# A change to a kernel

A Trainium2 kernel in raw Bass. Each change is traced through the code before it is run; then its result is given, and at the end why.

## The inputs

The reference program's inputs, by name, type and shape:

~~~text
x: float32 [8, 256, 128]
ctx_1024: float32 [8, 64, 128]
mask_BxS2_bk0: bool [8, 64]
L0_xattn_Wq: float32 [128, 128]
L0_xattn_bq: float32 [128]
L0_xattn_Wk: float32 [128, 128]
L0_xattn_bk: float32 [128]
L0_xattn_Wv: float32 [128, 128]
L0_xattn_bv: float32 [128]
L0_xattn_Wo: float32 [128, 128]
L0_xattn_bo: float32 [128]
L0_ffn_gate_w: float32 [128, 8]
L0_ffn_c_fc: float32 [8, 128, 512]
L0_ffn_fc_bias: float32 [8, 1, 512]
L0_ffn_c_proj: float32 [8, 512, 128]
L0_ffn_proj_bias: float32 [8, 1, 128]
L1_xattn_Wq: float32 [1024, 128]
L1_xattn_bq: float32 [1024]
L1_xattn_Wk: float32 [1024, 128]
L1_xattn_bk: float32 [1024]
L1_xattn_Wv: float32 [1024, 128]
L1_xattn_bv: float32 [1024]
L1_xattn_Wo: float32 [128, 1024]
L1_xattn_bo: float32 [128]
L1_ffn_Wq: float32 [128, 128]
L1_ffn_Wk: float32 [128, 128]
L1_ffn_Wv: float32 [128, 128]
L1_ffn_Wo: float32 [128, 128]
L1_ffn_bo: float32 [128]
L1_ffn_Wr: float32 [128, 8]
L1_ffn_We1: float32 [8, 128, 512]
L1_ffn_be1: float32 [8, 512]
L1_ffn_We2: float32 [8, 512, 128]
L1_ffn_be2: float32 [8, 128]
L1_ffn_ln1_g: float32 [128]
L1_ffn_ln1_b: float32 [128]
L1_ffn_ln2_g: float32 [128]
L1_ffn_ln2_b: float32 [128]
L2_xattn_Wq: float32 [128, 128]
L2_xattn_bq: float32 [128]
L2_xattn_Wkv: float32 [128, 256]
L2_xattn_bkv: float32 [256]
L2_xattn_Wout: float32 [128, 128]
L2_xattn_bout: float32 [128]
L2_ffn_gate_w: float32 [8, 128]
L2_ffn_ln_w: float32 [128]
L2_ffn_ln_b: float32 [128]
L2_ffn_fc1s: float32 [8, 512, 128]
L2_ffn_b1s: float32 [8, 512]
L2_ffn_fc2s: float32 [8, 128, 512]
L2_ffn_b2s: float32 [8, 128]
L3_xattn_fm_w: float32 [8, 8]
L3_xattn_fm_b: float32 [8]
L3_xattn_fc_w: float32 [128, 256]
L3_xattn_fc_b: float32 [128]
L3_ffn_weight: float32 [128, 128]
L3_ffn_alpha: float32 [1]
L3_ffn_bias: float32 [128]
~~~

## The kernel

This version passes the check below. Parts that the changes do not touch are left out, as marked.

~~~python
from contextlib import ExitStack
import numpy as np
import concourse.bass as bass
from concourse import mybir
F32 = mybir.dt.float32
F32R = mybir.dt.float32r
I32 = mybir.dt.int32
BF16 = mybir.dt.bfloat16
ALU = mybir.AluOpType
ACT = mybir.ActivationFunctionType
X_AXIS = mybir.AxisListType.X
B, TQ, D = 8, 256, 128
N = B * TQ
NT = N // 128
TK = 64
H, HD = 16, 8
C = H // 2
HD1 = 64
E, F = 8, 512
# ... lines 20 to 22 left out
def wait(eng, sem, value):
    if isinstance(value, int) and value <= 0:
        return
    eng.wait_ge(sem, value)
# ... lines 27 to 94 left out
def build(nc, t):
    cols = packs()
    with ExitStack() as ctx:
        def sb(name, shape, dt=F32):
            return ctx.enter_context(nc.sbuf_tensor(name, shape, dt))
        def sem(name):
            return ctx.enter_context(nc.semaphore(name))
        ps = ctx.enter_context(nc.psum_tensor("ps", [128, 8, 512], F32))
        cw = sb("cw", [128, cols.width])
        x = sb("x", [128, NT, D])
        xn = sb("xn", [128, NT, D])
# ... lines 106 to 119 left out
        xs = sb("xs", [128, 2, 2, D])
# ... lines 121 to 133 left out
        class AttnSignals:
            def __init__(self):
# ... lines 136 to 145 left out
                self.raw_done = sem("attn_raw_done")
# ... lines 147 to 159 left out
                self.y_done = sem("attn_y_done")
        class MoeSignals:
            def __init__(self):
                self.logits = sem("moe_logits")
# ... lines 164 to 169 left out
        class RowSignals:
            def __init__(self):
# ... lines 172 to 184 left out
                self.y_done = sem("row_y_done")
# ... lines 186 to 188 left out
        class ChoiceSignals:
            def __init__(self):
# ... lines 191 to 198 left out
                self.biased = sem("choice_biased")
                self.added = [sem("choice_added0"), sem("choice_added1")]
                self.back = [sem(f"choice_back{k}") for k in range(4)]
        class WideSignals:
            def __init__(self):
# ... lines 204 to 228 left out
                self.y_done = sem("wide_y_done")
        class SelfSignals:
            def __init__(self):
                self.ones = sem("self_ones")
                self.qk_raw = sem("self_qk_raw")
                self.raw_done = sem("self_raw_done")
# ... lines 235 to 250 left out
                self.y_done = sem("self_y_done")
# ... lines 252 to 264 left out
        rstd_done, xn_done, xT_raw = sem("ln_rstd_done"), sem("ln_xn_done"), sem("ln_xT_raw")
        ln_xT_done, ln_x_done, ln_saved = sem("ln_xT_done"), sem("ln_x_done"), sem("ln_saved")
        ln_scaled, ln_shift = sem("ln_scaled"), sem("ln_shift")
        shift = sb("shift", [128, 2, 2])
        class Norm:
# ... lines 270 to 281 left out
            def dve_stats(self, v, b, u):
                v.wait_ge(in_x, 16)
                wait(v, rstd_done, self.n0 + b)
                v.sem_inc(passed, 1)
                made = [marked(v.bn_stats(stats[:, u, k, :], self.tile(2 * b + k))) for k in range(2)]
                for k in range(2):
                    v.wait_ge(chain, made[k])
                    v.sem_inc(passed, 1)
                    v.bn_aggr(mv[:, u, k, :], stats[:, u, k, :]).then_inc(aggr_done, 1)
            def pool_rstd(self, g, b, u):
                g.wait_ge(aggr_done, 2 * (self.n0 + b) + 2)
                g.sem_inc(passed_pool, 1)
                g.tensor_scalar(rstd[:, u, :], mv[:, u, :, 1], self.eps, None, ALU.add).then_inc(eps_done, 1)
                g.wait_ge(eps_done, self.n0 + b + 1)
                g.tensor_tensor(rstd[:, u, :], rstd[:, u, :], K("minus_half"), ALU.pow).then_inc(rstd_done, 1)
            def pool_shift(self, g, b, u):
                g.wait_ge(rstd_done, self.n0 + b + 1)
                g.tensor_tensor(shift[:, u, :], mv[:, u, :, 0], rstd[:, u, :], ALU.mult).then_inc(ln_shift, 1)
                g.wait_ge(ln_shift, 2 * (self.f0 + b) + 1)
                g.tensor_scalar(shift[:, u, :], shift[:, u, :], -1.0, None, ALU.mult).then_inc(ln_shift, 1)
            def act_apply(self, a, b, u):
                wait(a, xT_raw, self.n0 + b)
                a.wait_ge(ln_shift, 2 * (self.f0 + b) + 2)
                for k in range(2):
                    ins = a.activation(xs[:, u, k, :], self.tile(2 * b + k), ACT.Identity, bias=shift[:, u, k:k + 1], scale=rstd[:, u, k:k + 1])
                ins.then_inc(xn_done, 1)
            def dve_apply(self, v, b, u):
                wait(v, xT_raw, self.n0 + b)
                v.wait_ge(rstd_done, self.n0 + b + 1)
                for k in range(2):
                    ins = v.scalar_tensor_tensor(xs[:, u, k, :], self.tile(2 * b + k), mv[:, u, k, 0:1],
                                                 rstd[:, u, k:k + 1].to_broadcast([128, D]), ALU.subtract, ALU.mult)
                if self.affine is None:
                    ins.then_inc(xn_done, 1)
                    return
                ins.then_inc(ln_scaled, 1)
                g, c = (K(n).unsqueeze(1).to_broadcast([128, 2, D]) for n in self.affine)
                v.wait_ge(ln_scaled, 2 * (self.a0 + b) + 1)
                v.tensor_tensor(xs[:, u, :, :], xs[:, u, :, :], g, ALU.mult).then_inc(ln_scaled, 1)
                v.wait_ge(ln_scaled, 2 * (self.a0 + b) + 2)
                out = xs[:, u, :, :] if self.rows is None else self.rows[:, bass.ds(2 * b, 2), :]
                v.tensor_tensor(out, xs[:, u, :, :], c, ALU.add).then_inc(xn_done, 1)
            def pe_transpose(self, p, b, u, bank):
                p.wait_ge(xn_done, self.n0 + b + 1)
                for k in range(2):
                    ins = p.transpose(bank[:, 128 * k:128 * k + 128], xs[:, u, k, :], ident)
                ins.then_inc(xT_raw, 1)
            def act_xT(self, a, b, u, bank):
                a.wait_ge(xT_raw, self.n0 + b + 1)
                a.activation(xnT[:, bass.ds(b * TQ, TQ)], bank, ACT.Copy).then_inc(ln_xT_done, 1)
            def pool_save(self, g, b, u):
                g.wait_ge(xn_done, self.n0 + b + 1)
                g.tensor_copy(self.keep[:, bass.ds(2 * b, 2), :], xs[:, u, :, :]).then_inc(ln_saved, 1)
        class PreSignals:
            def __init__(self):
                self.aggr_done = sem("pre_aggr_done")
                self.rstd_done = sem("pre_rstd_done")
                self.xn_done = sem("pre_xn_done")
                self.xT_raw = sem("pre_xT_raw")
# ... lines 341 to 347 stand in the diff
            def __init__(self, order, after=(), landed=None, more=None):
                self.n0, self.s, self.after, self.landed, self.more = B * order, pre_signals, after, landed, more
            def dve_stats(self, v, b):
                s, u = self.s, b % 2
                if b == 0:
                    for sm, value in self.after:
                        v.wait_ge(sm, value)
                if self.landed is not None:
                    sm, value = self.landed[b]
                    v.wait_ge(sm, value)
# ... lines 358 to 364 stand in the diff
                    v.wait_ge(chain, made[k])
                    v.sem_inc(passed, 1)
                    v.bn_aggr(pre_mv[:, u, k, :], pre_stats[:, u, k, :]).then_inc(s.aggr_done, 1)
            def pool_rstd(self, g, b):
# ... lines 369 to 384 stand in the diff
                p.wait_ge(s.xn_done, self.n0 + b + 1)
                for k in range(2):
                    ins = p.transpose(PRE_XT[:, 128 * k:128 * k + 128], pre_xs[:, b % 2, k, :], ident)
                ins.then_inc(s.xT_raw, 1)
            def act_xT(self, a, b):
                s = self.s
                a.wait_ge(s.xT_raw, self.n0 + b + 1)
                a.activation(xnT[:, TQ * b:TQ * b + TQ], PRE_XT, ACT.Copy).then_inc(s.xT_done, 1)
# ... lines 393 to 396 left out
        keys_r = sb("keys_r", [128, H, TQ], F32R)
        queries_r = sb("queries_r", [128, 2, 2, 4, TQ], F32R)
# ... lines 399 to 404 left out
        class XAttn:
            def __init__(self, layer, order, pre, ln, pe_after=(), sync_after=None, pool_after=()):
                self.pe_after, self.pool_after = pe_after, pool_after
                self.sync_after = pe_after if sync_after is None else sync_after
                parts = 2 if layer == 3 else 1
                self.L, self.parts, self.pre, self.ln = layer, parts, pre, ln
                self.n0 = B * order
                self.m0, self.q0 = B * order, order
# ... lines 413 to 444 left out
            def act_prepare(self, a):
                s, P = self.s, self.parts
                for part in range(P):
                    if part > 0:
                        a.wait_ge(s.k_split, self.q0 + part)
                    for t_ in range(4):
# ... lines 451 to 454 left out
                        elif part == 0:
                            ins = a.activation(dst, ps[:, 2 + t_, :], ACT.Exp, bias=K("fmb"))
                        else:
                            ins = a.activation(dst, ps[:, 2 + t_, :], ACT.Exp, bias=nfmb[:, 0:1], scale=-1.0)
                    ins.then_inc(s.k_done, 1)
                if P == 2:
                    a.wait_ge(s.v_raw, self.q0 + 1)
                    a.wait_ge(s.v_zero, self.q0 + 1)
                    for j in range(2):
                        for b0 in (0, 4):
                            for sg in range(2):
                                ins = a.activation(self.v_place(j, b0, sg), self.v_raw(j, b0), ACT.Exp, scale=1.0 - 2.0 * sg)
# ... lines 467 to 486 left out
                    ins.then_inc(s.v_done, 1)
            def pool_prepare(self, g):
                for sm, value in self.pool_after:
# ... lines 490 to 496 stand in the diff
                p.wait_ge(s.v_done, self.q0 + 1)
                p.wait_ge(s.k_split, self.q0 + P)
                def body(i, u, has):
                    w = 1 - u
                    if has(1):
                        b = i - 1
                        n = self.n0 + b
                        p.wait_ge(s.q_split, self.m0 + b + 1)
                        p.wait_ge(s.kb_done, self.m0 + P * b + P)
                        wait(p, s.mT_done, n)
                        wait(p, s.on_done, 2 * (self.m0 + b - 1))
# ... lines 508 to 517 left out
                    for r in range(2):
                        if has(0):
                            wait(p, s.raw_done, 2 * (self.m0 + i) + r)
                            if r == 0:
                                wait(p, ln_x_done, self.ln.r0 + i - 2)
                                p.wait_ge(self.pre.s.xT_done, self.pre.n0 + i + 1)
# ... lines 524 to 527 left out
                        if has(2) and r < P:
                            b = i - 2
                            if r == 0:
                                p.wait_ge(s.p_done, 2 * (self.n0 + b) + 2)
                                wait(p, s.on_done, 2 * (self.m0 + b))
                            wait(p, s.acc_out, self.m0 + P * b + r)
# ... lines 534 to 543 left out
                    if has(2):
                        b = i - 2
                        p.wait_ge(s.acc_out, self.m0 + P * b + P)
                        for k in range(2):
# ... lines 548 to 562 stand in the diff
                            if g == 0:
                                p.wait_ge(s.mT_done, n + 1)
                            wait(p, s.p_done, 2 * n - 1 + g)
                            for c in range(4 * g, 4 * g + 4):
# ... lines 567 to 570 left out
                                ins = p.matmul(out, sel_r[:, c, :], nmaxT[:, w, :], start=False, stop=True)
                            ins.then_inc(s.s_done, 1)
                        if has(2) and g == 0:
                            p.wait_ge(s.on_done, 2 * (self.m0 + b) + 2)
# ... lines 575 to 582 stand in the diff
                            wait(p, s.oT_done, self.m0 + P * b + g)
                            for k in range(2):
                                ins = p.transpose(ps[:, 7, 128 * k:128 * k + 128], on[:, k, g, :], ident)
                            ins.then_inc(s.oT_raw, 1)
                    if has(2):
                        p.wait_ge(s.oT_done, self.m0 + P * b + P)
# ... lines 589 to 593 left out
                        ins.then_inc(s.y_done, 1)
                self.rounds(body)
            def act(self, a):
                s, P = self.s, self.parts
                def body(i, u, has):
                    w = 1 - u
                    for r in range(2):
                        if has(0):
                            if r == 0:
                                wait(a, s.q_split, self.m0 + i)
                            a.wait_ge(s.q_raw, 2 * (self.m0 + i) + r + 1)
                            if P == 1:
                                for k in range(2):
                                    ins = a.activation(q_raw[:, 512 * r + 256 * k:512 * r + 256 * k + 256], ps[:, 7, 256 * k:256 * k + 256],
                                                       ACT.Identity, bias=K(f"bq{self.L}")[:, 2 * r + k:2 * r + k + 1])
                            else:
                                a.activation(q_raw[:, 512 * r:512 * r + 512], ps[:, 7, :], ACT.Exp, bias=K("fmb"))
                                ins = a.activation(q_raw[:, 1024 + 512 * r:1536 + 512 * r], ps[:, 7, :], ACT.Exp, bias=nfmb[:, 0:1], scale=-1.0)
                            ins.then_inc(s.raw_done, 1)
                        if has(2) and r < P:
                            b = i - 2
                            if r == 0:
                                wait(a, s.o_done, 2 * (self.m0 + b))
                            a.wait_ge(s.pv_done, self.m0 + P * b + r + 1)
                            a.activation(acc[:, 512 * r:512 * r + 512], ps[:, 6, :], ACT.Copy).then_inc(s.acc_out, 1)
                    if has(1):
                        n = self.n0 + i - 1
                        a.wait_ge(s.mT_raw, n + 1)
# ... lines 622 to 629 stand in the diff
                            wait(a, s.pv_done, self.m0 + P * (i - 2))
                            a.activation(pT[:, w, 4 * g:4 * g + 4, :].rearrange("p c q -> p (c q)"),
                                         S4[g].rearrange("p a n -> p (a n)"), ACT.Exp, scale=self.scale).then_inc(s.p_done, 1)
                        if has(2) and g < P:
# ... lines 634 to 639 stand in the diff
                def body(i, u, has):
                    w = 1 - u
                    if has(1):
                        n = self.n0 + i - 1
                        for k in range(2):
# ... lines 645 to 652 stand in the diff
                        m = self.m0 + i
                        v.wait_ge(s.raw_done, 2 * m + 2)
                        wait(v, s.q_split, m)
                        upper_made = marked(v.tensor_scalar(q_upper[:, 0:1024 * P].bitcast(I32), q_raw[:, 0:1024 * P].bitcast(I32), -4096,
                                                            K("split_sign")[:, 0:1].bitcast(I32), ALU.bitwise_and, ALU.bitwise_xor))
                    if has(2):
                        b = i - 2
                        m = self.m0 + b
                        for k in range(2):
                            v.wait_ge(s.o_done, 2 * m + k + 1)
                            wait(v, s.oT_raw, self.m0 + P * b)
# ... lines 664 to 666 left out
                            for part in range(P):
                                ins = v.tensor_tensor(
                                    on[:, k, part, :].rearrange("p (c j d) -> p c j d", c=C, j=2),
                                    o[:, :, 0:16 * P].rearrange("p c (j s d) -> p c j s d", j=2, s=P)[:, :, :, part, :],
                                    sums.unsqueeze(3).to_broadcast([128, C, 2, HD]), ALU.mult)
# ... lines 672 to 676 left out
                                               K("split_all")[:, 0:1], q_upper[:, 0:1024 * P], ALU.mult, ALU.add).then_inc(s.q_split, 1)
                    if has(2):
                        v.wait_ge(s.y_done, self.n0 + b + 1)
                        tiles = x[:, bass.ds(2 * b, 2), :]
# ... lines 681 to 688 stand in the diff
                def body(i, u, has):
                    if has(0):
                        if isinstance(i, int) and i == 0:
                            g.wait_ge(s.k_split, self.q0 + P)
                            g.wait_ge(s.v_done, self.q0 + 1)
                        wait(g, s.s_done, 2 * (self.n0 + i) - 2)
                        for part in range(P):
# ... lines 696 to 707 stand in the diff
        identr = sb("identr", [128, 128], F32R)
        identr_done = sem("identr_done")
        beta_dram = nc.dram_tensor("beta_rows", (B, C, 128), F32).ap()
# ... lines 711 to 723 left out
        small = sb("small", [128, 32])
        owner_f, owner = sb("owner_f", [1, 2 * N // 128 + E]), sb("owner", [1, 2 * N // 128 + E], I32)
        pos_back = sb("pos_back", [128, 2 * NT], I32)
# ... lines 727 to 730 left out
        rc = {n: sb(f"rc_{n}", [128, NT]) for n in ("m1", "m2", "idx", "e2", "den", "p1", "p2")}
        thr = sb("thr", [128, 1], I32)
        step4, cand4 = sb("step4", [128, 4], I32), sb("cand4", [128, 4], I32)
        cnt = sb("cnt", [128, 2])
        cnt3 = sb("cnt3", [128, 3], BF16)
        same_bf = sb("same_bf", [128, 128], BF16)
        idx = sb("idx", [128, 2 * N // 128 + E], I32)
# ... lines 738 to 742 left out
        class Moe:
# ... lines 744 to 747 left out
            def pe_logits(self, p):
                p.wait_ge(ln_xT_done, self.before.t0 + B)
                for t_ in range(NT):
                    ins = p.matmul(ps[:, 0, E * t_:E * t_ + E], xnT[:, 128 * t_:128 * t_ + 128], K(f"gate{self.L}"), start=True, stop=True)
                ins.then_inc(self.s.logits, 1)
# ... lines 753 to 756 left out
            def probs(self, v):
                s = self.s
                after = lambda ins: v.wait_ge(s.chain, self.link(ins))
                v.wait_ge(s.logits, self.L + 1)
                lg = tiles8(ps[:, 0, 0:128])
                after(v.tensor_reduce(rc["m1"][:, :], lg, X_AXIS, ALU.max))
                v.tensor_tensor(rt["val"][:, :, :], lg, bc(rc["m1"]), ALU.subtract).then_inc(s.logits_read, 1)
                v.wait_ge(s.exp_out, self.r0 + 1)
# ... lines 765 to 768 left out
            def act_probs(self, a):
                a.wait_ge(self.s.logits_read, self.r0 + 1)
                a.activation(rt["tmp"][:, :, :], rt["val"][:, :, :], ACT.Exp).then_inc(self.s.exp_out, 1)
            def top2(self, v):
# ... lines 773 to 784 left out
                v.tensor_tensor(rc["p2"][:, :], rc["m2"][:, :], rc["m1"][:, :], ALU.subtract).then_inc(s.logits_read, 1)
            def dve_logits(self, v):
                v.wait_ge(self.s.logits, self.L + 1)
# ... lines 788 to 790 left out
            def act_pair(self, a, n):
                a.wait_ge(self.s.logits_read, self.r0 + n)
                a.activation(rc["e2"][:, :], rc["p2"][:, :], ACT.Exp).then_inc(self.s.exp_out, 1)
            def pair_probs(self, v, n):
                after = lambda ins: v.wait_ge(self.s.chain, self.link(ins))
                v.wait_ge(self.s.exp_out, self.r0 + n)
# ... lines 797 to 828 left out
        BLOCKS = [E * CAP0 // 128, 2 * N // 128 + E]
        row_signals = RowSignals()
# ... lines 831 to 837 left out
        class Experts:
# ... lines 839 to 849 left out
            def dve_positions(self, v):
# ... lines 851 to 894 left out
                for q in range(4):
                    at = 8 * q
                    v.tensor_tensor(lane[:, at:at + 8, :], pos_lo[:, at:at + 8].unsqueeze(2).to_broadcast([128, 8, 128]),
                                    K("iota").bitcast(I32).unsqueeze(1).to_broadcast([128, 8, 128]), ALU.is_equal).then_inc(self.s.lanes_done, 1)
# ... lines 899 to 907 left out
            def sync_rows(self, sp):
                rows = self.rows.rearrange("(t p) n -> p t n", p=128)
                for b in range(B):
                    sp.wait_ge(ln_saved, self.norm.k0 + b + 1)
                    sp.dma_start(rows[:, 2 * b:2 * b + 2, :], self.norm.keep[:, 2 * b:2 * b + 2, :]).then_inc(self.s.rows_out, 16)
            def sync_first(self, sp):
                sp.wait_ge(self.moe.s.logits, self.L + 1)
# ... lines 915 to 920 left out
            def sync(self, sp):
                s, per = self.s, CAP0 // 128
                results = self.results.rearrange("(b p) n -> p b n", p=128)
                for b in range(self.n):
                    sp.wait_ge(s.y_done, self.n0 + b + 1)
# ... lines 926 to 954 left out
            def pe_transpose(self, p, b):
                s = self.s
                slot, count = self.ring(b)
                p.wait_ge(s.row_in[slot], count)
                if b >= 2:
                    p.wait_ge(s.t_done, self.n0 + b - 1)
                p.transpose(ps[:, b % 2, 0:128], tok_x[:, slot, :], ident).then_inc(s.t_raw, 1)
# ... lines 962 to 977 left out
            def pe_fc2(self, p, b):
# ... lines 979 to 983 left out
                if b >= 2:
                    p.wait_ge(s.y_done, self.n0 + b - 1)
# ... lines 986 to 1002 left out
            def act(self, a):
                s = self.s
                for b in range(self.n):
# ... lines 1006 to 1008 left out
                    for c in range(FC):
                        ins = a.activation(tok_h[:, b % 2, c, :], ps[:, 2 + b % 2, 128 * c:128 * c + 128], self.gelu,
                                           bias=self.slot(b).bias1[:, c:c + 1])
# ... lines 1012 to 1018 left out
            def dve_pick(self, v, b):
                s = self.s
                if b >= 3:
                    v.wait_ge(s.y_done, self.n0 + b - 2)
# ... lines 1023 to 1040 left out
            def dve_result(self, v, b):
# ... lines 1042 to 1047 left out
                v.tensor_tensor(tok_y[:, b % 4, :], ps[:, 4 + b % 2, 0:128], self.slot(b).bias2, ALU.add).then_inc(s.y_done, 1)
# ... lines 1049 to 1056 left out
        class Choice:
# ... lines 1058 to 1071 left out
            def sync_first(self, sp):
                sp.wait_ge(self.moe.logits, 3)
                for e in range(6):
                    self.sync_weights(sp, e)
            def sync_zeros(self, sp):
                s = self.s
                sp.wait_ge(s.base_done, 1)
                sp.dma_start(sums1_dram.rearrange("(t p) n -> p t n", p=128), xn[:, :, :]).then_inc(s.sums_out, 16)
            def pool_zeros(self, g):
                g.memset(xn[:, :, :], 0.0).then_inc(self.s.base_done, 1)
            def sync_rows(self, sp):
# ... lines 1083 to 1087 left out
                for b in range(B):
                    sp.wait_ge(xn_done, self.inner.n0 + b + 1)
# ... lines 1090 to 1093 left out
            def sync_rest(self, sp):
                s = self.s
                sums = sums_dram.rearrange("(t p) n -> p t n", p=128)
                for e in range(6, E):
                    sp.wait_ge(self.r.fc2_done, self.n0 + e - 5)
                    sp.wait_ge(s.biased, e - 5)
# ... lines 1100 to 1103 left out
                for k in range(4):
                    sp.dma_start(x[:, 4 * k:4 * k + 4, :], sums[:, 4 * k:4 * k + 4, :]).then_inc(s.back[k], 16)
                    sp.dma_start(xn[:, 4 * k:4 * k + 4, :], sums1[:, 4 * k:4 * k + 4, :]).then_inc(s.back[k], 16)
# ... lines 1107 to 1149 left out
            def dve_lists(self, v):
# ... lines 1151 to 1165 left out
                v.tensor_tensor(pairs(oh_hi), rank_hi.unsqueeze(2).to_broadcast([128, NT * E, 16]), iota, ALU.is_equal).then_inc(s.routed, 1)
# ... lines 1167 to 1170 left out
                v.tensor_tensor(slot_rows.rearrange("p (a b) -> p a b", a=8), slot_list.unsqueeze(1).to_broadcast([128, 8, 16]),
                                K("slot_low").unsqueeze(2).to_broadcast([128, 8, 16]), ALU.mult).then_inc(s.routed, 1)
# ... lines 1173 to 1215 left out
            def pe_transpose(self, p, e):
                s, u = self.r, e % 2
                p.wait_ge(s.row_in[e % 4], 4 * self.n0 + 32 * (e // 4) + 32)
                if e >= 2:
                    p.wait_ge(s.t_done, self.n0 + e - 1)
                for h in range(2):
                    ins = p.transpose(ps[:, u, 128 * h:128 * h + 128], xg[:, e, h, 0:D], ident)
                ins.then_inc(s.t_raw, 1)
# ... lines 1224 to 1253 left out
            def act(self, a):
                s = self.r
                for e in range(E):
# ... lines 1257 to 1259 left out
                    for c in range(FC):
                        a.wait_ge(s.fc1_done, self.n0 + FC * e + 2 * (c // 2) + 2)
                        a.activation(hg[:, u, c, :], ps[:, 2 + 2 * u + c // 2, 256 * (c % 2):256 * (c % 2) + 256], ACT.Gelu_apprx_tanh,
                                     bias=self.slots[e % 6].bias1[:, c:c + 1]).then_inc(s.gelu_done, 1)
# ... lines 1264 to 1351 left out
        keep = on[:, :, :, :].rearrange("p k a d -> p (k a d)")
# ... lines 1353 to 1361 left out
        class Wide:
# ... lines 1363 to 1400 left out
            def act_prepare(self, a):
                s = self.s
                a.wait_ge(s.zero, 1)
                for c in range(C):
# ... lines 1405 to 1407 left out
                    for kind in range(2):
                        bias = K("bk1" if kind == 0 else "bv1")
# ... lines 1410 to 1417 left out
            def dve_prepare(self, v):
                s = self.s
                for k in range(4):
                    v.wait_ge(row_signals.y_out[k], 16 * BLOCKS[0] // 4)
# ... lines 1422 to 1453 left out
                v.tensor_tensor(beta_parts[:, 1, :], beta_flat, beta_parts[:, 0, :], ALU.subtract).then_inc(s.part_done, 1)
# ... lines 1455 to 1474 left out
            def pe(self, p):
# ... lines 1476 to 1478 left out
                def body(t):
                    if t < 2 * B:
                        b, k = t // 2, t % 2
                        p.wait_ge(ln_xT_done, self.before.t0 + b + 1)
# ... lines 1483 to 1491 left out
                    if t >= 7 and t % 2 == 1:
                        b = (t - 7) // 2
                        p.wait_ge(ln_x_done, self.ln.r0 + b + 1)
# ... lines 1495 to 1503 left out
                    if 0 <= t - 3 < 2 * B:
# ... lines 1505 to 1507 left out
                        if k == 0 and b >= 2:
                            p.wait_ge(ln_x_done, self.ln.r0 + b - 1)
                            p.wait_ge(ln_xT_done, self.ln.t0 + b - 1)
                        for c in range(C):
                            ins = p.matmul(ps[:, b % 2, 128 * k:128 * k + 128], by_key[:, n % 2, c, :], VW[:, b, c, :], start=(c == 0), stop=(c == C - 1))
                        ins.then_inc(s.y_done, 1)
                self.units(body)
            def act(self, a):
                s = self.s
                def body(t):
# ... lines 1518 to 1526 left out
                    if 0 <= t - 2 < 2 * B:
                        n = t - 2
                        a.wait_ge(s.pt_raw, n + 1)
                        if n >= 2:
                            a.wait_ge(s.y_done, n - 1)
# ... lines 1532 to 1534 left out
            def dve(self, v):
                s = self.s
                heads = lambda ap: ap.rearrange("p (h k) -> p h k", k=TK)
                def body(t):
                    if t < 2 * B:
# ... lines 1540 to 1545 left out
                        v.tensor_tensor(heads(weighed[t % 3]), banks, nmax[:, u, 0, 0:H].unsqueeze(2).to_broadcast([128, H, TK]),
                                        ALU.subtract).then_inc(s.sub_done, 1)
# ... lines 1548 to 1555 left out
                    if t >= 5 and t % 2 == 1 and (t - 5) // 2 < B:
                        b = (t - 5) // 2
                        v.wait_ge(s.y_done, 2 * b + 2)
                        tiles = x[:, 2 * b:2 * b + 2, :]
                        v.tensor_tensor(tiles, tiles, ps[:, b % 2, 0:256].rearrange("p (a d) -> p a d", a=2), ALU.add).then_inc(ln_x_done, 1)
                        v.wait_ge(ln_x_done, self.ln.r0 + b + 1)
                        self.ln.dve_stats(v, b, b % 2)
                self.units(body)
            def pool(self, g):
                s = self.s
                def body(t):
# ... lines 1567 to 1577 left out
                    if 0 <= t - 1 < 2 * B:
# ... lines 1579 to 1581 left out
                        g.tensor_tensor(probs, probs, rsum[:, n % 2, :].unsqueeze(2).to_broadcast([128, H, TK]), ALU.mult).then_inc(s.pn_done, 1)
# ... lines 1583 to 1600 left out
        class SelfAttn:
# ... lines 1602 to 1608 left out
            def pe(self, p):
# ... lines 1610 to 1644 left out
                def project(b, r):
                    if r == 0:
                        p.wait_ge(ln_xT_done, self.before.t0 + b + 1)
                    wait(p, s.raw_done, 4 * b + r)
# ... lines 1649 to 1657 left out
                def body(i, is_in):
                    o, b, n = i - 3, i - 2, i - 1
                    for g in range(NG):
# ... lines 1661 to 1673 left out
                        if g == 3 and is_in(o):
                            p.wait_ge(s.on_done, 2 * o + 2)
                            if is_in(i - 4):
                                p.wait_ge(ln_xT_done, self.ln.t0 + i - 3)
# ... lines 1678 to 1682 left out
                        if g == 3 and is_in(o):
# ... lines 1684 to 1688 left out
                            ins.then_inc(s.y_done, 1)
                        if g >= 4 and is_in(n):
                            natural(n, g - 4)
                        if g >= 4 and is_in(i):
                            if g == 4:
                                wait(p, ln_x_done, self.ln.r0 + o + 1 if is_in(o) else 0)
                                wait(p, ln_xT_done, self.ln.t0 + i - 3 if is_in(i - 4) else 0)
# ... lines 1696 to 1709 left out
            def act(self, a):
                s = self.s
                def body(i, is_in):
                    o, b, n = i - 3, i - 2, i - 1
                    for g in range(NG):
                        if is_in(b):
                            a.wait_ge(s.s_done, NG * b + g + 1)
                            wait(a, s.pv_done, 4 * b + g // 2 - 1)
                            a.activation(spT[g % 4].rearrange("p h c q -> p (h c q)"),
                                         ps[:, 2 + 2 * (g % 2):4 + 2 * (g % 2), :].rearrange("p a n -> p (a n)"), ACT.Exp,
                                         scale=HD ** -0.5).then_inc(s.p_done, 1)
                        if g == 0 and is_in(i - 4):
                            self.ln.act_xT(a, i - 4, i % 2, ps[:, 7, 0:256])
                        if g == 3 and is_in(o):
                            a.wait_ge(s.oT_raw, o + 1)
                            wait(a, s.y_done, o)
                            a.activation(oT[:, 0, :], ps[:, 7, 0:256], ACT.Copy).then_inc(s.oT_done, 1)
                        if g >= 4 and is_in(i):
# ... lines 1728 to 1730 left out
                            a.activation(raw[:, 512 * r:512 * r + 512], ps[:, 7, :], ACT.Copy).then_inc(s.raw_done, 1)
# ... lines 1732 to 1748 left out
            def dve_split(self, v, b, half, order, out):
                s = self.s
                both = raw[:, 1024 * half:1024 * half + 1024]
                v.wait_ge(s.raw_done, 4 * b + 2 * half + 2)
# ... lines 1753 to 1768 left out
            def dve(self, v):
# ... lines 1770 to 1776 left out
                def body(i, is_in):
# ... lines 1778 to 1786 left out
                    if is_in(o):
                        v.wait_ge(s.y_done, o + 1)
                        v.tensor_tensor(res[:, 2 * o:2 * o + 2, :], xn[:, 2 * o:2 * o + 2, :],
                                        ps[:, 7, 256:512].rearrange("p (a d) -> p a d", a=2), ALU.add).then_inc(ln_x_done, 1)
                        v.wait_ge(ln_x_done, self.ln.r0 + o + 1)
# ... lines 1792 to 1801 left out
            def pool(self, g):
                s = self.s
                def body(i, is_in):
                    o, b, n = i - 3, i - 2, i - 1
                    for t_ in range(4):
                        if is_in(n):
# ... lines 1808 to 1810 left out
                            g.tensor_tensor(skblk[:, 4 * t_:4 * t_ + 4, :], kp[:, SK * t_:SK * t_ + SK].unsqueeze(1).to_broadcast([128, 4, SK]),
                                            K("quad_mask").unsqueeze(2).to_broadcast([128, 4, SK]), ALU.mult).then_inc(s.kblk_done, 1)
# ... lines 1813 to 1820 left out
        class Ternary:
# ... lines 1822 to 1838 left out
            def pe(self, p):
                s = self.s
                p.wait_ge(s.w_done, 1)
                def body(i, u, has):
                    if has(0):
                        p.wait_ge(ln_xT_done, self.before.t0 + i + 1)
# ... lines 1845 to 1853 left out
            def act(self, a):
                s = self.s
                def body(i, u, has):
                    if has(0):
                        a.wait_ge(s.o_raw, i + 1)
                        wait(a, s.t_done, i - 1)
                        a.activation(yT3[:, u, :], ps[:, 2 + u, 0:256], ACT.Identity, bias=K("b3")).then_inc(s.o_done, 1)
# ... lines 1861 to 1869 left out
            def sync(self, sp):
                s = self.s
                for b in range(B):
                    sp.wait_ge(s.x_done, b + 1)
# ... lines 1874 to 1880 stand in the diff
        ln_b = Norm(x, 1e-5, residual=False)
        nb = NormPhase(ln_b, dve_after=[(row_signals.returned, 2 * NT)])
        ln_c = Norm(x, 1e-5, keep=xn, shifted=True)
        wide = Wide(ln_b, ln_c)
        ln_d = Norm(res, 1e-6, affine=("ln1_g", "ln1_b"), keep=res)
        selfa = SelfAttn(ln_c, ln_d)
        m1 = Moe(1, ln_d)
        x1 = Experts(1, ln_d, m1, ACT.Gelu, res)
# ... lines 1889 to 1902 stand in the diff
        @block.sync
        def _(sp):
            a0.sync_prepare(sp)
# ... lines 1906 to 1909 left out
            c2.sync_zeros(sp)
# ... lines 1911 to 1913 left out
            wide.sync_prepare(sp)
            x0.sync(sp)
            wide.sync_beta(sp)
            wide.sync(sp)
            a2.sync_prepare(sp)
# ... lines 1919 to 1921 left out
            c2.sync_first(sp)
            c2.sync_rows(sp)
            a3.sync_prepare(sp)
            c2.sync_rest(sp)
            fin.sync(sp)
        @block.vector
        def _(v):
# ... lines 1929 to 1935 left out
            m0.dve_logits(v)
# ... lines 1937 to 2016 left out
        def _(g):
# ... lines 2018 to 2020 left out
            g.wait_ge(c2.s.sums_out, 16)
# ... lines 2022 to 2138 left out
~~~

## The check

Each version is built for the chip and then run in the instruction-level simulator with its race detector on. The run must end, and the outputs must be finite and agree with the reference within bounds. A version can fail by a data race, a semaphore race, a deadlock, NaN or inf, wrong values, a read of memory that it has not written, or a refusal by the build. The simulator fills memory that was never written with NaN and refuses most reads of bytes that still belong to an earlier tile.

## Change 1, to the kernel above

~~~diff
--- before.py
+++ after.py
@@ -341,7 +341,7 @@
                 self.xT_done = sem("pre_xT_done")
         pre_signals = PreSignals()
         pre_stats, pre_mv = sb("pre_stats", [128, 2, 2, 6]), sb("pre_mv", [128, 2, 2, 2])
-        pre_rstd = sb("pre_rstd", [128, 2, 2])
+        pre_rstd, pre_shift = sb("pre_rstd", [128, 2, 2]), sb("pre_shift", [128, 2, 2])
         pre_xs = kT[:, 0, :].rearrange("p (u k d) -> p u k d", u=2, k=2)
         PRE_XT = ps[:, 7, 256:512]
         class PreNorm:
@@ -358,7 +358,7 @@
                     v.sem_inc(passed, 1)
                     tiles = x[:, 2 * b:2 * b + 2, :]
                     linked(v, v.tensor_tensor(tiles, tiles, self.more[:, 2 * b:2 * b + 2, :], ALU.add))
-                wait(v, s.rstd_done, 2 * (self.n0 + b - 1))
+                wait(v, s.rstd_done, 4 * (self.n0 + b - 1))
                 v.sem_inc(passed, 1)
                 made = [marked(v.bn_stats(pre_stats[:, u, k, :], x[:, 2 * b + k, :])) for k in range(2)]
                 for k in range(2):
@@ -369,16 +369,21 @@
                 s, u = self.s, b % 2
                 g.wait_ge(s.aggr_done, 2 * (self.n0 + b) + 2)
                 g.sem_inc(passed_pool, 1)
+                if b >= 2:
+                    g.wait_ge(s.xn_done, self.n0 + b - 1)
                 g.tensor_scalar(pre_rstd[:, u, :], pre_mv[:, u, :, 1], 1e-5, None, ALU.add).then_inc(s.rstd_done, 1)
-                g.wait_ge(s.rstd_done, 2 * (self.n0 + b) + 1)
+                g.wait_ge(s.rstd_done, 4 * (self.n0 + b) + 1)
                 g.tensor_tensor(pre_rstd[:, u, :], pre_rstd[:, u, :], K("minus_half"), ALU.pow).then_inc(s.rstd_done, 1)
-            def dve_apply(self, v, b):
+                g.wait_ge(s.rstd_done, 4 * (self.n0 + b) + 2)
+                g.tensor_tensor(pre_shift[:, u, :], pre_mv[:, u, :, 0], pre_rstd[:, u, :], ALU.mult).then_inc(s.rstd_done, 1)
+                g.wait_ge(s.rstd_done, 4 * (self.n0 + b) + 3)
+                g.tensor_scalar(pre_shift[:, u, :], pre_shift[:, u, :], -1.0, None, ALU.mult).then_inc(s.rstd_done, 1)
+            def act_apply(self, a, b):
                 s, u = self.s, b % 2
-                wait(v, s.xT_raw, self.n0 + b - 1)
-                v.wait_ge(s.rstd_done, 2 * (self.n0 + b) + 2)
+                wait(a, s.xT_raw, self.n0 + b - 1)
+                a.wait_ge(s.rstd_done, 4 * (self.n0 + b) + 4)
                 for k in range(2):
-                    ins = v.scalar_tensor_tensor(pre_xs[:, u, k, :], x[:, 2 * b + k, :], pre_mv[:, u, k, 0:1],
-                                                 pre_rstd[:, u, k:k + 1].to_broadcast([128, D]), ALU.subtract, ALU.mult)
+                    ins = a.activation(pre_xs[:, u, k, :], x[:, 2 * b + k, :], ACT.Identity, bias=pre_shift[:, u, k:k + 1], scale=pre_rstd[:, u, k:k + 1])
                 ins.then_inc(s.xn_done, 1)
             def pe_transpose(self, p, b):
                 s = self.s
@@ -490,7 +495,7 @@
                     g.wait_ge(sm, value)
                 g.memset(self.v_all, 0.0).then_inc(self.s.v_zeroing, 1)
             def rounds(self, body):
-                for i in range(-2, B + 3):
+                for i in range(-3, B + 4):
                     body(i, i % 2, lambda lag, i=i: 0 <= i - lag < B)
             def pe(self, p):
                 s, P, CG = self.s, self.parts, self.CG
@@ -548,15 +553,13 @@
                             for g in range(2 * P):
                                 ins = p.transpose(ps[:, (6, 1)[k], 128 * g:128 * g + 128], acc[:, 256 * g + 128 * k:256 * g + 128 * k + 128], ident)
                             ins.then_inc(s.o_done, 1)
-                    if has(3):
+                    if has(4) or has(-1):
                         if has(0):
                             p.wait_ge(s.raw_done, 2 * (self.m0 + i) + 2)
-                        wait(p, ln_x_done, self.ln.r0 + i - 2)
-                        self.ln.pe_transpose(p, i - 3, w, ps[:, 7, 0:256])
+                        wait(p, ln_x_done, self.ln.r0 + min(max(i - 2, 0), B))
+                    if has(4):
+                        self.ln.pe_transpose(p, i - 4, u, ps[:, 7, 0:256])
                     if has(-1):
-                        if has(0):
-                            p.wait_ge(s.raw_done, 2 * (self.m0 + i) + 2)
-                        wait(p, ln_x_done, self.ln.r0 + i - 2)
                         self.pre.pe_transpose(p, i + 1)
                     for g in range(2):
                         if has(1):
@@ -575,8 +578,8 @@
                             if has(0):
                                 p.wait_ge(s.raw_done, 2 * (self.m0 + i) + 2)
                             wait(p, ln_x_done, self.ln.r0 + b)
-                            if has(3):
-                                p.wait_ge(ln_xT_done, self.ln.t0 + i - 2)
+                            if has(4):
+                                p.wait_ge(ln_xT_done, self.ln.t0 + i - 3)
                             if has(-1):
                                 p.wait_ge(self.pre.s.xT_done, self.pre.n0 + i + 2)
                         if has(2) and g < P:
@@ -622,8 +625,8 @@
                         a.activation(nmaxT[:, w, :], MT_RAW, ACT.Copy).then_inc(s.mT_done, 1)
                     if has(-1):
                         self.pre.act_xT(a, i + 1)
-                    if has(3):
-                        self.ln.act_xT(a, i - 3, w, ps[:, 7, 0:256])
+                    if has(4):
+                        self.ln.act_xT(a, i - 4, u, ps[:, 7, 0:256])
                     for g in range(2):
                         if has(1):
                             a.wait_ge(s.s_done, 2 * n + g + 1)
@@ -634,6 +637,10 @@
                             wait(a, s.y_done, self.n0 + b)
                             a.wait_ge(s.oT_raw, self.m0 + P * b + g + 1)
                             a.activation(oT[:, g, :], ps[:, 7, 0:256], ACT.Copy).then_inc(s.oT_done, 1)
+                    if has(-2):
+                        self.pre.act_apply(a, i + 2)
+                    if has(3):
+                        self.ln.act_apply(a, i - 3, w)
                 self.rounds(body)
             def dve(self, v):
                 s, P, CG = self.s, self.parts, self.CG
@@ -645,8 +652,6 @@
                             v.wait_ge(s.nat_done, 2 * n + k + 1)
                             v.tensor_reduce(nmax[:, w, k, 0:H], ps[:, 2 * k:2 * k + 2, :].rearrange("p a (h k) -> p (a h) k", k=TK),
                                             X_AXIS, ALU.max, negate=True).then_inc(s.max_done, 1)
-                    if has(-1):
-                        self.pre.dve_apply(v, i + 1)
                     if has(3):
                         self.ln.dve_apply(v, i - 3, w)
                     if has(0):
@@ -681,8 +686,8 @@
                         v.tensor_tensor(tiles, tiles, ps[:, 7, 256:512].rearrange("p (a d) -> p a d", a=2), ALU.add).then_inc(ln_x_done, 1)
                         v.wait_ge(ln_x_done, self.ln.r0 + b + 1)
                         self.ln.dve_stats(v, b, u)
-                    if has(-2):
-                        self.pre.dve_stats(v, i + 2)
+                    if has(-3):
+                        self.pre.dve_stats(v, i + 3)
                 self.rounds(body)
             def pool(self, g):
                 s, P = self.s, self.parts
@@ -696,12 +701,13 @@
                             g.tensor_tensor(kb[:, u, part, :, :].rearrange("p (t h) k -> p t h k", t=4),
                                             k_split[:, part, :, bass.ds(i * TK, TK)].unsqueeze(2).to_broadcast([128, 4, 4, TK]),
                                             K("quad_mask").unsqueeze(1).unsqueeze(3).to_broadcast([128, 4, 4, TK]), ALU.mult).then_inc(s.kb_done, 1)
+                    if has(4) and self.ln.keep is not None:
+                        self.ln.pool_save(g, i - 4, u)
                     if has(2):
                         self.ln.pool_rstd(g, i - 2, u)
-                    if has(-2):
-                        self.pre.pool_rstd(g, i + 2)
-                    if has(3) and self.ln.keep is not None:
-                        self.ln.pool_save(g, i - 3, 1 - u)
+                        self.ln.pool_shift(g, i - 2, u)
+                    if has(-3):
+                        self.pre.pool_rstd(g, i + 3)
                 self.rounds(body)
         nfmb = sb("nfmb", [128, 1])
         sel_r = sb("sel_r", [128, C, 128], F32R)
@@ -1874,7 +1880,7 @@
                     sp.dma_start(t["out"][:, 2 * b:2 * b + 2, :], x[:, 2 * b:2 * b + 2, :]).then_inc(s.out_done, 16)
                 sp.wait_ge(s.out_done, 16 * B)
         pre0 = PreNorm(0, after=[(in_x, 16)])
-        ln_a = Norm(x, 1e-5, keep=xn)
+        ln_a = Norm(x, 1e-5, keep=xn, shifted=True)
         a0 = XAttn(0, 0, pre0, ln_a)
         m0 = Moe(0, ln_a)
         x0 = Experts(0, ln_a, m0, ACT.Gelu, x)
@@ -1889,14 +1895,14 @@
         ln_e = Norm(res, 1e-6, affine=("ln2_g", "ln2_b"), residual=False, transposed=False)
         ne = NormPhase(ln_e, add_to=x, returns=x1)
         pre2 = PreNorm(1, after=[(xT_raw, ln_e.n0 + B)])
-        a2 = XAttn(2, 1, pre2, Norm(x, 1e-5, keep=xn), [(row_signals.y_done, sum(BLOCKS))], sync_after=[(wide.s.y_done, 2 * B)],
+        a2 = XAttn(2, 1, pre2, Norm(x, 1e-5, keep=xn, shifted=True), [(row_signals.y_done, sum(BLOCKS))], sync_after=[(wide.s.y_done, 2 * B)],
                    pool_after=[(row_signals.fc2_done, sum(BLOCKS))])
         ln_g = Norm(xn, 1e-5, affine=("lnw", "lnb"), residual=False, rows=xn_rows, transposed=False)
         m2 = Moe(2, a2.ln)
         c2 = Choice(a2.ln, ln_g, m2.s)
         ng = NormPhase(ln_g, dve_after=[(ln_saved, a2.ln.k0 + B)])
         pre3 = PreNorm(2, landed=[(c2.s.back[b // 2], 32) for b in range(B)], more=xn)
-        a3 = XAttn(3, 2, pre3, Norm(x, 1e-5), [(c2.s.biased, E)], sync_after=[(m2.s.logits, 3)],
+        a3 = XAttn(3, 2, pre3, Norm(x, 1e-5, shifted=True), [(c2.s.biased, E)], sync_after=[(m2.s.logits, 3)],
                    pool_after=[(c2.s.idx_done, 1)])
         fin = Ternary(a3.ln)
         block = ctx.enter_context(nc.Block())
~~~

### Trace

1. Hunks in order.
 - Allocation: `pre_shift` [128,2,2] added.
 - `PreNorm.dve_stats`: wait on `rstd_done` goes from 2 to 4 per block.
 - `pool_rstd`: a wait on `xn_done` for b >= 2, then four increments (eps, pow, mult, negate). `dve_apply` becomes `act_apply` on ScalarE, writing `pre_xs`.
 - `rounds`: range(-2, B+3) becomes range(-3, B+4), so i runs -3..11.
 - `pe`: the residual norm's transpose moves from lag 3 to lag 4, slot `u`, bank 7 columns 0:256; waits merged; `ln_xT_done` threshold becomes t0 + i - 3.
 - `act`: `act_xT` at lag 4; at the round's end new `pre.act_apply(a, i + 2)` and `ln.act_apply(a, i - 3, w)`, touching `xs`, `xn_done`.
 - `dve`: the `has(-1)` pre apply goes; pre stats move to lag -3.
 - `pool`: `pool_save` at lag 4 with `u`, placed first; `pool_shift` added; pre rstd at lag -3.
 - Constructors: `ln_a`, a2's and a3's Norm get `shifted=True`.

2. Pre-norm counts: does the four-step chain agree? Block b leaves `rstd_done` at 4*(n0+b)+4. Pool waits at +1, +2 and +3 between its own steps; ScalarE waits at +4. For b=0, n0=0, the values are 1, 2, 3, 4. DVE stats for b=1 wait for 4*(0+1-1)=0 and for b=2 wait for 4, so `pre_mv` slot 0 is rewritten only after Pool's chain of block 0 has read it. Layer order 1 has n0=8 and b=0: it waits for 28, which earlier layers reach. The counts hold.

3. Slot reuse of `pre_rstd` and `pre_shift`: Pool at b=2 overwrites slot 0, which ScalarE reads for b=0. `g.wait_ge(s.xn_done, self.n0 + b - 1)` asks for 1, given by ScalarE's activation of b=0. For b=0 of the next layer no such wait runs, but DVE and PE work of whole earlier phases lies between. `act_apply` for b=2 asks `xT_raw` >= 1, the transposes of block 0, before overwriting `pre_xs` slot 0. Closed.

4. Could the pre pipeline deadlock? Block 0: stats and rstd in round -3, apply at the end of ScalarE's round -2, transpose in round -1 (`has(-1)`), `act_xT` in round -1. Middle block 4: stats round 1, apply end of round 2, transpose round 3. Block 7: stats round 4, apply round 5, transpose round 6. Each consumer sits a round later; Pool's wait for `xn_done` of b-2 at round b-3 points to ScalarE's round b-4. No cycle shows. `pre_xs` lives in `kT[:, 0, :]`; the other lines using `kT` are left out, so nothing is claimed about them.

5. Lag and slots of the residual norm. Stats in round b+2 use `u` = b%2. Apply at round b+3 uses `w` = 1-u, again b%2. Transpose, `act_xT` and save at round b+4 use `u`, b%2. All slots agree. The last block, b=7, is transposed at i=11, the final round. The wait `min(max(i - 2, 0), B)` stays between r0 and r0+8.

6. Who now performs the residual norm's apply? In `act`:
 `if has(3): self.ln.act_apply(a, i - 3, w)`.
 In `dve` the removed pair is only `if has(-1): self.pre.dve_apply(v, i + 1)`. The next lines stay as unchanged context:
 `if has(3): self.ln.dve_apply(v, i - 3, w)`.
 So both engines apply the same block. Does `dve_apply` skip itself for a shifted Norm? Its printed body has no such test. It writes `xs[:, u, k, :]` and, with `self.affine is None` (true for all three attention norms), runs `ins.then_inc(xn_done, 1)`. `act_apply` writes the same bytes of `xs` and also runs `ins.then_inc(xn_done, 1)`.

7. First trip by hand, ln_a with n0=0 as the first norm: i=3, b=0, w=0. DVE waits `rstd_done` >= 1, writes `xs[:,0]` and raises `xn_done` to 1. ScalarE in round 3 goes through two exponentials and the `oT_raw` wait, then waits `ln_shift` >= 2, writes `xs[:,0]` and raises `xn_done` to 2. Are the two writes ordered? ScalarE's `oT_raw` wait goes back through PE's wait for `on_done` to DVE work issued later than `dve_apply`, so an order by that chain is possible in this round, if completion is carried by DVE's queue.

8. The readers settle it. Pool in round 4 runs `pool_save(g, 0, 0)`: `g.wait_ge(xn_done, self.n0 + b + 1)`, that is >= 1, and then copies `xs[:,0]` to `keep`. DVE's increment alone meets that. Does Pool hold another wait on ScalarE's write? Ahead of the save, its round-4 kb work waits `s_done` >= 2*4-2 = 6, reached when PE ends the score matmuls of n=2 in round 3. ScalarE still has its g=1 exponential to run after that `s_done`, and only then its `act_apply`. So nothing orders ScalarE's write of `xs[:,0]` with Pool's read. This is a data race on SBUF.

9. PE for the same block: round 4 waits `raw_done` >= 2*4+2 = 10, which ScalarE raises in round 4, after issuing `act_apply`. That orders PE in middle rounds through the ScalarE queue. At i=10, block 6, `has(0)` and `has(2)` are false, so no such wait is there, and `xn_done` is far above 7 already.

10. Carry-over: eight blocks with two increments leave `xn_done` at 16 after the first attention layer, while the code counts 8 per Norm. If ln_b starts at n0=8, its PE waits for 9..16 are met before any of its blocks is normalised, so transposes can read `xs` ahead of its writers. The line that sets `n0` is left out, but every use follows 8 per Norm. In addition, the two producers make an increment count that no longer names one writer, a semaphore fault of the same root.

11. Remaining places. `pool_shift` waits and counts two per block; `act_apply` asks for 2*(f0+b)+2, consistent provided the unseen constructor counts shifted norms in `f0`. `act_apply` operands are SBUF activations with [128,1] scale and bias, legal on ScalarE. The `ln_xT_done` wait t0+i-3 matches `act_xT(i-4)`. No deadlock comes from the kept `dve_apply`: at b=1 in round 4 it waits `xT_raw` >= 1, produced by PE's round 4 after DVE's maxima, which DVE has already issued.

12. Weighing. The kept DVE apply beside the new ScalarE apply is a double write of `xs` with doubled `xn_done`. It is met first as Pool's copy of `xs[:,0]` in round 4 of the first layer, unordered with ScalarE's write. The doubled semaphore comes next, as either a semaphore race or early transposes in later norms; wrong values could only follow. The expected failure is a data race, with a semaphore race the nearest alternative.

Verdict before the run: it fails with a data race (chance of passing: 3 in 100).

### Result

The version failed with a data race.

~~~text
RaceCondition: Single-core race (core 0)
READ(xs) without proper synchronization with prior op WRITE(xs) which is Activation instruction #53, but this READ is only synchronized with Activation instructions through #49.
Prior Instruction I-12374 : ACT Activation wait:S[ln_shift]>=2 out=[dt.float32@xs_set:[[512, 128], [1, 128]]] in=[dt.float32@x_set:[[2048, 128], [1, 128]], dt.float32@shift_set:[[4, 128], [1, 1]], dt.float32@rstd_set:[[4, 128], [1, 1]], 0] func=ActivationFunctionType.Identity 
Current Instruction I-14439 :  PL TensorCopy wait:S[ln_xn_done]>=1 out=[dt.float32@xn_set:[[2048, 128], [1, 256]]] in=[dt.float32@xs_set:[[512, 128], [1, 256]]]  update:S[ln_saved]++1
~~~

## Trying a fix

Steps 6 and 8 found it: the kept `dve_apply` is the extra producer. Prior I-12374 is Activation #53, `act_apply` writing `xs`; current I-14439 is Pool's save, whose `ln_xn_done` >= 1 leaves it synchronized only through #49. ScalarE must be the only applier, so the Vector call goes.

~~~diff
--- before.py
+++ after.py
@@ -653,6 +653,4 @@
                             v.tensor_reduce(nmax[:, w, k, 0:H], ps[:, 2 * k:2 * k + 2, :].rearrange("p a (h k) -> p (a h) k", k=TK),
                                             X_AXIS, ALU.max, negate=True).then_inc(s.max_done, 1)
-                    if has(3):
-                        self.ln.dve_apply(v, i - 3, w)
                     if has(0):
                         m = self.m0 + i
~~~

With one increment per block, `xn_done` again names ScalarE's write for `pool_save` and `pe_transpose`. Pool's save of block b-2 precedes `pool_shift` of block b, so slot reuse is ordered; the round-11 transpose waits for an apply queued after the round-10 `act_xT`. Left-out users of `kT` and the unseen `f0` count could still hide a second fault, but a pass is likelier. Chance of passing: 82 in 100.

The patched version passed the check.

The run confirms that deleting the kept call is enough for the check; the patched version was not run on a chip. It cures the fault and gives up no part of the change: the apply stays on ScalarE. The forecast's order by "Pool's save" does not reach a3: `shifted=True` there comes without `keep`, so no save runs. There `pool_rstd` and `pool_shift` of block b follow stats that wait for `y_done`, and PE's work for it waits for the `oT_done` that ScalarE raises after `act_apply` of block b-2. The forecast marks `kT` and `f0` as left out.

## Why change 1 failed

The deciding rule follows from the code's counts: a wait for at least a count by itself vouches for a write only if that count cannot be reached without the write's own increment or one that is ordered after the write. Before the change VectorE was the only applier of these norms, with one increment per block, so `self.n0 + b + 1` named its write.

On a chip the Trainium skill calls unsynchronized access to one memory a real hazard. Both writers compute the same normalization, so this read alone may differ only by rounding. The surplus of eight increments likely releases later norms early (not run; the `n0` line is left out).

The trace in hindsight. Step 8 decided it, after step 6 found the two applies; its 2*4-2 = 6 recounts correctly.

Step 4 is false where it says "Each consumer sits a round later": block 0's rstd shares round -3 with its stats, and `act_xT` shares round -1 with the transpose. Its rounds for blocks 4 and 7 recount correctly.

Step 10 (`n0` of ln_b) and the `f0` remark in step 11 rest on left-out lines; step 3's claim about the next layer's first block quotes no line. The failing run confirms the race of step 8 only; whether the two writes of step 7 are ordered is not reported. The doubled `xn_done` of step 10 is absent from the patched version, where ScalarE alone increments it for the attention norms. Whether it would have failed by itself was not run.

To carry over. When a step is moved to another engine, check that the old call is gone from the old engine's body, not just that the new one is added. Then count the increments of its semaphore per block against what each reader waits for.
